# A change to a kernel

A Trainium2 kernel in raw Bass. Each change is traced through the code before it is run; then its result is given, and at the end why.

## The inputs

From the reference program:

~~~python
kernel_name = 'mk_macaron_d1_jaxref_r4_a535d3'
~~~

The reference program's inputs, by name, type and shape:

~~~text
L0_attn_x: float32 [1, 4096, 256]
L0_attn_WQ: float32 [16, 16, 256]
L0_attn_WK: float32 [16, 16, 256]
L0_attn_WV: float32 [16, 16, 256]
L0_attn_WO: float32 [16, 256, 16]
L0_ffn_W_exp: float32 [256, 1024]
L0_ffn_b_exp: float32 [1024]
L0_ffn_up_weights: float32 [10, 512, 2, 2]
L0_ffn_up_bias: float32 [1024]
L0_ffn_down_weights: float32 [10, 512, 2, 2]
L0_ffn_W_con: float32 [1024, 256]
L0_ffn_b_con: float32 [256]
L0_ffn_down_bias: float32 [256]
~~~

## The kernel

This version passes the check below. Parts that the changes do not touch are left out, as marked.

~~~python
import concourse.bass as bass
from concourse import mybir
from contextlib import ExitStack
f32 = mybir.dt.float32
f32r = mybir.dt.float32r
i32 = mybir.dt.int32
bf16 = mybir.dt.bfloat16
ALU = mybir.AluOpType
ACT = mybir.ActivationFunctionType
AX = mybir.AxisListType
S, D, H, DH = 4096, 256, 16, 16
HID, STAGES = 1024, 10
P = 128
TILE = 512
NT = S // TILE
NB = S // P
BT = TILE // P
DK = D // P
HB = HID // P
INNER = 7
DV = DH + 1
PARTS = 2
GROUPS = 3
NEXT = 64
SC = GROUPS * DH
SM = SC + PARTS
EPS = 1e-5
RSQRT_BITS = 0x5F3759DF
ORDER = [5, 4, 3, 2, 1, 0, 6, 7]
RANK = {j: ORDER.index(j) for j in ORDER}
CH = [(j, c) for j in ORDER for c in range(j, -1, -1)]
NCH = len(CH)
# ... lines 33 to 39 stand in the diff
       for j in range(NT)]
MX0_START = [sum(len(m) for m in MX0[:j]) for j in range(NT)]
H_AHEAD = 6
# ... lines 43 to 52 stand in the diff
def place(j):
    return (j + 2) % NT
W_LEN = w_offset(INNER)
MU_ORDER = (0, 2, 1, 3)
def program(nc, x, w_exp_t, up_w, outer, down_w, w_con, b_con, down_b, wq, wk, wv, wo, out):
    ctx = ExitStack()
    with ctx:
        def sb(name, shape, dt=f32):
            return ctx.enter_context(nc.sbuf_tensor(name, shape, dt))
        def sem(name):
            return ctx.enter_context(nc.semaphore(name))
        X = sb("X", [P, NB, D])
        OA = sb("OA", [P, NB, D])
        V = sb("V", [P, NB, H, DV])
# ... lines 67 to 73 stand in the diff
        WQ, WK, WO = (sb(n, [P, DK, D]) for n in ("WQ", "WK", "WO"))
        XN = sb("XN", [P, BT, D])
        XTH, XTL = (sb(n, [P, DK, TILE]) for n in ("XTH", "XTL"))
        X2 = sb("X2", [P, PARTS, DK, TILE])
        X2H, X2L = X2[:, 0, :, :], X2[:, 1, :, :]
        W2 = sb("W2", [P, PARTS, 3, DK, D])
        WH, WL = W2[:, 0, :, :, :], W2[:, 1, :, :, :]
        G = PG
# ... lines 82 to 100 left out
        MXP = sb("MXP", [P, NB, NT])
# ... lines 102 to 104 left out
        PS = ctx.enter_context(nc.psum_tensor("PS", [P, 8 * 512], f32))
        def bank(b, n=512):
            return PS[:, b * 512:b * 512 + n]
# ... lines 108 to 115 left out
        def turn_bank(kind, i):
            return 2 + TURNS.index((kind, i)) % 2
        def before_in_bank(kind, i):
            n = TURNS.index((kind, i))
            return TURNS[n - 2] if n >= 2 else None
        GH, GL = (t[:, :].rearrange("p (b t) -> p b t", b=HB) for t in (KT, QT))
        MDH = W2[:, :, :, :, :].rearrange("p a w k d -> p (a w k d)")[:, 0:HB * D].rearrange("p (b d) -> p b d", b=HB)
        MDL = X2[:, :, :, :].rearrange("p a k t -> p (a k t)").rearrange("p (b d) -> p b d", b=HB)
        CK, CQ, NK, NQ = KT[0:NEXT, :], QT[0:NEXT, :], KT[NEXT:P, :], QT[NEXT:P, :]
        oa = OA[:, :, :].rearrange("p a b -> p (a b)")
        vv = V[:, :, :, :].rearrange("p a b c -> p (a b c)")
# ... lines 127 to 132 stand in the diff
            return dict(w=w, a=[t[:, a:a + HID], t[:, a + HID:a + 2 * HID]])
        FOLD_A = 2 * HB * (D + 1)
        FU, FD = fold_scratch(oa), fold_scratch(vv)
        V_TAIL = NB * H * DV - DK * D
        WV = vv[:, V_TAIL:V_TAIL + DK * D].rearrange("p (k d) -> p k d", k=DK)
        BW = D + 1
        WE = g_[:, 0:HB * BW].rearrange("p (b d) -> p b d", b=HB)
        WC = MD
        T0 = oa[:, 0:HB * BW].rearrange("p (b d) -> p b d", b=HB)
        T1 = oa[:, HB * BW:2 * HB * BW].rearrange("p (b d) -> p b d", b=HB)
        TT = oa[:, FOLD_A + HID:FOLD_A + HID + HB * BW].rearrange("p (b d) -> p b d", b=HB)
        AT = oa[:, FOLD_A:FOLD_A + HID]
# ... lines 145 to 148 left out
        const_rdy, dve_seq, pool_seq = sem("const_rdy"), sem("dve_seq"), sem("pool_seq")
        in_up, in_down = ([sem(f"{n}{s}") for s in range(INNER)] for n in ("in_up", "in_down"))
        in_we, in_wc, in_d, in_proj, in_bias = (
            sem(n) for n in ("in_we", "in_wc", "in_d", "in_proj", "in_bias"))
        x_in = [sem(f"x_in{t}") for t in range(NT)]
        a_up, a_down = sem("a_up"), sem("a_down")
        fold_ps, mix_a, mix_v, mu_ps, mu_ev, mu_low, xt_high = (
            sem(n) for n in ("fold_ps", "mix_a", "mix_v", "mu_ps", "mu_ev", "mu_low", "xt_high"))
        at_ps, at_ev, md_ps, md_ev, gb_rdy, ob_rdy = (
            sem(n) for n in ("at_ps", "at_ev", "md_ps", "md_ev", "gb_rdy", "ob_rdy"))
        bns_done, ln_step, var_rdy, std_rdy = sem("bns_done"), sem("ln_step"), sem("var_rdy"), sem("std_rdy")
        xn_rdy, tr_ps, xt_rdy, xb_rdy = sem("xn_rdy"), sem("tr_ps"), sem("xt_rdy"), sem("xb_rdy")
        ot_rdy, x2_half = sem("ot_rdy"), sem("x2_half")
        w_high, w_low, x2_high, x2_rdy = sem("w_high"), sem("w_low"), sem("x2_high"), sem("x2_rdy")
        os_out = [sem(f"os_out{i}") for i in range(O_BUFFERS)]
        ld_o = [sem(f"ld_o{i}") for i in range(2)]
        h_ps, gelu_done, y_ps, y_ev = sem("h_ps"), sem("gelu_done"), sem("y_ps"), sem("y_ev")
        qk_ps, hi_done, parts_done = (
            sem(n) for n in ("qk_ps", "hi_done", "parts_done"))
        parts_out = [sem(f"parts_out{i}") for i in range(4)]
        v_ps, v_ev = sem("v_ps"), sem("v_ev")
        att_init = sem("att_init")
# ... lines 171 to 186 stand in the diff
            return 2 * t + 2 if t < NT - 1 else 2 * NT - 1
        def seq_f2(k):
            return 2 * NT + k
        def tile_at(k):
            return ORDER[k]
# ... lines 192 to 195 left out
        Y_W0, Y_LAST = NT, 3 * NT - 1
# ... lines 197 to 229 left out
        def mix_steps(down):
            order = (9, 8, 7) if down else (7, 8, 9)
            wt = DD if down else DU
            for k, s in enumerate(order):
                t = 2 ** (s - INNER)
                for b in range(HB):
# ... lines 236 to 238 left out
                    yield k, b, b & ~t, b | t, wt[:, s - INNER, pb, ia:ia + 1], wt[:, s - INNER, pb, ib:ib + 1]
        def mix_src(down, k, b):
            if k == 0:
                return wc_block(b) if down else bank(b, BW)
            w = D if down else BW
            return (T0, T1)[k % 2][:, b, 0:w]
        def mix_dst(down, k, b):
# ... lines 246 to 267 stand in the diff
            w = dst[:, w_offset(s):w_offset(s + 1)]
            if n < 32:
                eng.dma_start(w, rows.unsqueeze(1).to_broadcast([P // n, n, HB * 2 * n])).then_inc(sig, 16)
            else:
# ... lines 272 to 275 left out
        def _(sp):
            for w in range(4):
                sp.sem_inc(parts_out[w], 16)
            for s in range(0, INNER, 2):
                inner_weights(sp, up_w, FU["w"], s, in_up[s])
            for t in range(NT):
                sp.dma_start(X[:, t * BT:(t + 1) * BT, :], x_v[t]).then_inc(x_in[t], 16)
                if t == 1:
                    sp.dma_start(WE[:, :, :], w_exp_t.rearrange("(b p) d -> p b d", p=P)).then_inc(in_we, 16)
                    for s in range(INNER):
                        inner_weights(sp, down_w, FD["w"], s, in_down[s])
                    sp.dma_start(WC[:, :, :], w_con.rearrange("(b p) d -> p b d", p=P)).then_inc(in_wc, 16)
                    sp.wait_ge(in_wc, 16)
            for b, d in ((b_con, OB[:, :]), (down_b, OB2)):
                sp.dma_start(d, b.rearrange("(o d) -> o d", o=1).to_broadcast([P, D])).then_inc(in_bias, 16)
            for d, w in ((WQ, wq), (WK, wk), (WV, wv), (WO, wo)):
                sp.dma_start(d[:, :, :], w.rearrange("(k p) n -> p k n", p=P)).then_inc(in_proj, 16)
# ... lines 293 to 301 left out
            def load_m(i):
                g = i % 2
                sp.wait_ge(mt_ev, i + 1)
                half = NB // 2
                c0 = (1 - g) * (S // 2)
                for to, sig in ((CQ, m_ld[g]), (NQ, m_ld_n[g])) if i >= 2 * (H - 1) else ((CQ, m_ld[g]),):
                    rows = to[SC:SM, c0:c0 + S // 2].rearrange("a (b q t) -> a b q t", b=half, q=BT)
                    for q in range(BT):
                        sp.dma_start(rows[:, :, q, :], MT[g][q * Q32:(q + 1) * Q32, :]).then_inc(sig, 16)
# ... lines 311 to 315 left out
            def load_sums(k):
                j = tile_at(k)
                q = (H - 1) * NT + k
                sp.wait_ge(os_out[q % O_BUFFERS], 16 * (q // O_BUFFERS + 1))
                if k >= 2:
                    sp.wait_ge(ot_rdy, k - 1)
                ts = slice(j * TILE, (j + 1) * TILE)
                for i in range(DK):
                    hs = slice(i * P // DH, (i + 1) * P // DH)
                    sp.dma_start(OT[k % 2][:, i, :], o_parts[hs, 0:DH, ts]).then_inc(ld_o[k % 2], 16)
                    sp.dma_start(SUMS[k % 2][:, i, :], o_parts[hs, DH:DV, ts].to_broadcast([P // DH, DH, TILE])
                                 ).then_inc(ld_o[k % 2], 16)
            for t in range(NT):
                for w in range(4):
                    sp.wait_ge(parts_done, t * 4 + w + 1 + FREE_QK)
                    dst = scratch["q" if w < 2 else "k"][:, (w % 2) * P:(w % 2 + 1) * P, t * TILE:(t + 1) * TILE]
                    sp.dma_start(dst.rearrange("a p t -> p a t"), SP3[w][:, :, :]
                                 ).then_inc(parts_out[w], 16)
                    if w == 1:
                        if t == NT - 1:
                            load_m(0)
                        sp.wait_ge(parts_out[0], 16 * (t + 2))
                        load_q(NQ, 0, t, ld_nq[t])
                        load_q(CQ, 0, t, ld_cq[t])
                if t == 0:
                    sp.wait_ge(att_init, 1)
                sp.wait_ge(parts_out[2], 16 * (t + 2))
                load_k(NK, 0, t, ld_nk[t])
# ... lines 344 to 352 stand in the diff
                    sp.wait_ge(mx_ps, max(h * NMX + BT * (n + 1), AHEAD * BT))
                    sp.sem_inc(passed[3], 1)
                    if j == NT - 1:
                        load_k(NK, h + 1, c, ld_nk[c])
                    if c == 0:
                        load_q(NQ, h + 1, j, ld_nq[j])
# ... lines 359 to 365 stand in the diff
                    if c == 0:
                        load_q(CQ, h + 1, j, ld_cq[j])
                for h, j in tile_ended(s - 2):
                    store_sums(h, j)
                for h, j in tile_ended(s - 3):
                    if h == H - 1 and RANK[j] < 2:
                        load_sums(RANK[j])
            out_v = out.rearrange("(t b p) d -> t p b d", p=P, b=BT)
            for k in range(NT):
# ... lines 375 to 377 left out
                sp.wait_ge(y_ev, ((y_f2(k) if k < NT - 1 else Y_LAST) + 1) * BT + FREE_Y)
                sp.dma_start(out_v[t], X[:, tile_blocks(t), :]).then_inc(out_done, 16)
            sp.wait_ge(out_done, 16 * NT)
            for g in range(2):
                sp.wait_ge(m_ld[g], 16 * BT * H)
                sp.wait_ge(m_ld_n[g], 16 * BT)
        @block.gpsimd
        def _(pool):
            seq = [0]
            def link(ins):
                seq[0] += 1
                ins.then_inc(pool_seq, 1)
                pool.wait_ge(pool_seq, seq[0])
            link(nc.gpsimd.memset(ident[:, :], 0.0))
            nc.gpsimd.affine_select(out=ident[:, :], in_=ident[:, :], compare_op=ALU.not_equal, fill=1.0, base=0,
                                    pattern=[[-1, P]], channel_multiplier=1).then_inc(const_rdy, 1)
            link(nc.gpsimd.memset(MASK[:, :], 0.0))
            nc.gpsimd.affine_select(out=MASK[:, :], in_=MASK[:, :], compare_op=ALU.is_ge, fill=-1e30, base=3 * P,
                                    pattern=[[-1, TILE + 3 * P]], channel_multiplier=1).then_inc(const_rdy, 1)
            pool.wait_ge(const_rdy, 2)
            nc.gpsimd.memset(NK[NEXT // 2:NEXT, :], 1.0)
            nc.gpsimd.memset(CK[NEXT // 2:NEXT, :], 1.0).then_inc(att_init, 1)
            pool.wait_ge(att_init, 1)
            inner_product(nc.gpsimd, FD, link, in_down)
            pool.sem_inc(a_down, 1)
            def add_bias(t, n):
                pool.wait_ge(xn_rdy, n + 1)
                nc.gpsimd.tensor_tensor(X[:, tile_blocks(t), :], X[:, tile_blocks(t), :],
                                        OB[:, :].unsqueeze(1).to_broadcast([P, BT, D]), ALU.add).then_inc(xb_rdy, 1)
            pool.wait_ge(ob_rdy, 1)
            for t in range(NT):
# ... lines 409 to 440 stand in the diff
                    nc.gpsimd.tensor_tensor(GL[:, b, :].bitcast(f32r), G[:, b, :], GH[:, b, :], ALU.subtract
                                            ).then_inc(gl_rdy, 1)
            for k in range(NT):
                add_bias(tile_at(k), k + 2 * NT)
                low_hidden(k)
        @block.scalar
        def _(act):
            act.sem_inc(gelu_done, FREE_H)
            act.sem_inc(v_ev, FREE_V)
# ... lines 450 to 457 left out
            def mix_a_side(down, stages, blocks=range(HB)):
                for k, b, ia, ib, wa, wb in mix_steps(down):
# ... lines 460 to 465 left out
                    nc.scalar.activation(TT[:, b, 0:D if down else BW], mix_src(down, k, ia), ACT.Copy,
                                         scale=wa).then_inc(mix_a, 1)
# ... lines 468 to 485 left out
            def take_md():
# ... lines 487 to 489 left out
                for i in range(4):
                    act.wait_ge(md_ps, i + 1)
                    nc.scalar.activation(MD[:, 2 * i:2 * i + 2, :].rearrange("p a b -> p (a b)"), bank(5 + i % 3), ACT.Copy,
                                         scale=0.5).then_inc(md_ev, 1)
# ... lines 494 to 503 left out
            def take_v(t, blocks=range(BT)):
                for b in blocks:
                    act.wait_ge(v_ps, t * BT + b + 1)
                    nc.scalar.activation(V[:, t * BT + b, :, 0:DH],
                                         y_bank(b).rearrange("p (h v) -> p h v", v=DH), ACT.Copy
                                         ).then_inc(v_ev, 1)
            for t in range(NT + 1):
                if t == NT:
# ... lines 512 to 517 left out
                    nc.scalar.activation(X2H[:, 1, :].bitcast(f32r), bank(1), ACT.Copy).then_inc(x2_half, 1)
# ... lines 519 to 525 left out
                elif t < NT:
# ... lines 527 to 531 left out
                if t == 0:
                    take_md()
                    high_weights()
                    std(1, slice(0, NB - 2 * BT))
# ... lines 536 to 564 stand in the diff
                gelus(k + NT, y_f2(k) - 1)
                std(k + NT + 3, slice(0, BT))
            act.wait_ge(gl_rdy, (NT - 1) * HB)
            gelus(2 * NT - 1, Y_LAST)
        @block.vector
        def _(dve):
            seq = [0]
            def link(ins):
                seq[0] += 1
                ins.then_inc(dve_seq, 1)
                dve.wait_ge(dve_seq, seq[0])
            dve.sem_inc(y_ev, FREE_Y)
            dve.sem_inc(parts_done, FREE_QK)
            dve.sem_inc(mx_red, FREE_MX)
            nc.vector.memset(MXP[:, :, :], -3e38)
            inner_product(nc.vector, FU, link, in_up)
            dve.sem_inc(a_up, 1)
            def stats(t, b):
                nc.vector.bn_stats(BNS[:, block_at(t, b), :].rearrange("p o s -> p (o s)"),
                                   X[:, block_at(t, b), :].rearrange("p o d -> p (o d)")).then_inc(bns_done, 1)
# ... lines 585 to 590 left out
            def finish_stats(k, cols, w, done, before_std=None, here=False):
# ... lines 592 to 594 left out
                L = [LN[:, i, 0:w] for i in range(4)]
# ... lines 596 to 607 left out
                if here:
# ... lines 609 to 612 left out
                    for n in range(3):
                        link(nc.vector.tensor_tensor(L[0], r, r, ALU.mult))
                        link(nc.vector.scalar_tensor_tensor(L[1], L[0], -0.5, v, ALU.mult, ALU.mult))
                        last = nc.vector.scalar_tensor_tensor(r, L[1], 1.5, r, ALU.add, ALU.mult)
# ... lines 617 to 623 left out
            def normalize(dst, t, before):
                if before is not None:
                    dve.wait_ge(tr_ps, before)
                for b in range(BT):
                    last = nc.vector.tensor_scalar(
# ... lines 629 to 665 left out
            def projected_parts_last(t):
                dve.wait_ge(tr_ps, seq_p(t) + 1)
                nc.vector.tensor_copy(X2H[:, 0, :].bitcast(f32r), bank(0)).then_inc(x2_high, 1)
# ... lines 669 to 679 left out
            def low_weights():
                for n, i in enumerate(MU_ORDER):
                    cols = slice((i % 2) * 512, (i % 2 + 1) * 512)
                    dve.wait_ge(mu_ev, n + 1)
                    nc.vector.tensor_tensor(MUL[:, i // 2, cols].bitcast(f32r), bank(2 + n), MU[:, i // 2, cols],
                                            ALU.subtract).then_inc(mu_low, 1)
            def split_step(g, grp, k):
                i = 2 * g + grp
                nb = NB // 2
# ... lines 689 to 696 stand in the diff
                    dve.wait_ge(m_step, i * 3 + k)
                    if k == 1:
                        ins = nc.vector.tensor_copy(mp[0].bitcast(f32r), r)
                    elif k == 2:
                        ins = nc.vector.tensor_tensor(mp[1].bitcast(f32r), r, mp[0], ALU.subtract)
                    else:
                        ins = nc.vector.transpose(MT[grp][:, :], MP[:, grp, :, :].rearrange("p a b -> p (a b)"))
                ins.then_inc(m_step if k < 3 else mt_ev, 1)
            def residual_block(t, y, b, beside=()):
                for item in beside:
# ... lines 707 to 709 left out
                nc.vector.tensor_tensor(xb, y_bank(b, y), xb, ALU.add).then_inc(y_ev, 1)
            def residual_stats(t, y):
                for b in range(BT):
                    dve.wait_ge(y_ev, y * BT + b + 1 + FREE_Y)
                    stats(t, b)
            def low_parts(t, beside):
                for w in range(4):
                    u = t * 4 + w
                    dve.wait_ge(hi_done, u + 1)
                    nc.vector.tensor_tensor(SP3[w][:, 1, :].bitcast(f32r), bank(turn_bank("qk", u)), SP3[w][:, 0, :],
                                            ALU.subtract).then_inc(parts_done, 1)
# ... lines 721 to 723 left out
            def maximum0(j, i):
                n, qs = MX0[j][i]
                maximum(MX0_START[j] + i, n, qs)
            def maximum(seq, n, qs, b=None):
                j, c = CH[n]
                b = 4 + qs % 2 if b is None else b
                dve.wait_ge(mx_ps, seq + 1)
                dst = MXP[:, BT * place(j) + qs, c:c + 1]
                if j == c:
                    w = (qs + 1) * P
                    s = bank(b, w)
                    dve.sem_inc(passed[1], 1)
                    nc.vector.tensor_tensor_reduce(out=s, in0=s, in1=MASK[:, 3 * P - qs * P:3 * P - qs * P + w],
                                                   scale=1.0, scalar=-3e38, op0=ALU.add, op1=ALU.max,
                                                   accum_out=dst).then_inc(mx_red, 1)
                else:
                    nc.vector.tensor_reduce(dst, bank(b), AX.X, ALU.max).then_inc(mx_red, 1)
            for t in range(NT + 1):
# ... lines 742 to 778 left out
                if t < NT:
# ... lines 780 to 782 left out
                    for b in range(BT):
                        residual_block(t, t, b, beside_y(late, soon, t, b))
                        if t:
                            dve.wait_ge(y_ev, t * BT + b + 1 + FREE_Y)
                            stats(t, b)
                        if t == 0 and b == 1:
                            finish_stats(1, slice(2 * BT, NB), NB - 2 * BT, NB)
                            low_projections()
                            dve.wait_ge(at_ps, 2)
                            dve.wait_ge(w_low, 3)
                            nc.vector.memset(V[:, :, :, DH:DV], 1.0)
                    if t == 0:
# ... lines 795 to 807 stand in the diff
                link(nc.vector.reciprocal(sums[:, :, :], sums[:, :, :]))
                nc.vector.tensor_tensor(XT2B[:, :, :], ot[:, :, :], sums[:, :, :], ALU.mult).then_inc(ot_rdy, 1)
            def projected(k, y):
# ... lines 811 to 814 left out
                finish_stats(k + NT + 2, tile_blocks(t), BT, 2 * NB + k * BT + BT, here=k == 0)
            scaled(0)
            projected(0, Y_W0)
# ... lines 818 to 820 left out
            nc.vector.tensor_tensor(MDL.bitcast(f32r), MD[:, :, :], MDH, ALU.subtract).then_inc(mdl_rdy, 1)
# ... lines 822 to 833 left out
            for b in range(BT):
                residual_block(tile_at(NT - 1), Y_LAST, b)
        @block.tensor
# ... lines 837 to 843 stand in the diff
            for b in range(HB):
                mm(bank(b, BW), AU[:, b * P:(b + 1) * P], WE[:, b, :], start=True, stop=True).then_inc(fold_ps, 1)
            pe.wait_ge(mix_v, HB)
            def transposes(src, src_rdy, n, seq):
                pe.wait_ge(src_rdy, n + 1)
                if not (isinstance(seq, int) and seq == 0):
                    pe.wait_ge(xt_rdy, seq)
                for k in range(DK):
                    for b in range(BT):
                        last = nc.tensor.transpose(bank(tr_bank(seq) + k)[:, b * P:(b + 1) * P],
                                                   src[:, b, k * P:(k + 1) * P], ident[:, :])
                last.then_inc(tr_ps, 1)
            def turn_free(kind, i):
                before = before_in_bank(kind, i)
                if before and before[0] == "h":
                    pe.wait_ge(gelu_done, before[1] + 1 + FREE_H)
                elif before:
                    pe.wait_ge(parts_done, before[1] + 1 + FREE_QK)
            def fold_down():
                pe.wait_ge(a_down, 1)
                for i in range(2):
                    for k in range(4):
                        b = 4 * i + k
                        last = nc.tensor.transpose(PS[:, (6 + i) * 512 + k * P:(6 + i) * 512 + (k + 1) * P],
                                                   AD[:, b * P:(b + 1) * P], ident[:, :])
                    last.then_inc(at_ps, 1)
                pe.wait_ge(at_ev, 2)
                pe.wait_ge(mix_v, 6 * HB)
                for i in range(4):
                    if i == 3:
                        pe.wait_ge(md_ev, 1)
                    for k in range(2):
                        b = 2 * i + k
                        last = mm(bank(5 + i % 3)[:, k * D:(k + 1) * D], AT[:, b * P:(b + 1) * P],
                                  T1[:, b, 0:D], start=True, stop=True)
                    last.then_inc(md_ps, 1)
            def up_block(b, dst, beside=()):
                for k in range(DK):
                    for w, x in ((MU, XTH), (MU, XTL), (MUL, XTH)):
                        last = mm(dst, w[:, k, b * P:(b + 1) * P].bitcast(f32r), x[:, k, :].bitcast(f32r),
# ... lines 884 to 888 left out
            def v_blocks(t, behind_v, beside=()):
                pe.wait_ge(xt_rdy, seq_p(t) + 1)
                for b in range(BT):
# ... lines 892 to 901 left out
                    for k in range(DK):
                        high, low = WH[:, 2, k, :], WL[:, 2, k, :]
                        for i, (x, wt) in enumerate(((X2H, high), (X2H, low), (X2L, high))):
                            last = mm(y_bank(b), x[:, k, cols].bitcast(f32r), wt.bitcast(f32r),
                                      start=(k == 0 and i == 0), stop=(k == DK - 1 and i == 2))
                    last.then_inc(v_ps, 1)
            def y_block(b, lhs, rhs, nk, beside=(), y=None):
                for k in range(nk):
                    last = mm(y_bank(b, y), lhs[:, k, b * P:(b + 1) * P], rhs[:, k, :],
# ... lines 911 to 914 left out
                last.then_inc(y_ps, 1)
            def maximum0(j, i):
                seq = MX0_START[j] + i
# ... lines 918 to 923 left out
                pe.wait_ge(mx_red, seq + 1)
                maximum(seq, *MX0[j][i], lower=i % 2 == 1)
            def maximum(seq, n, qs, b=None, lower=False):
                j, c = CH[n]
                w = (qs + 1) * P if j == c else TILE
# ... lines 929 to 941 stand in the diff
                for k in range(4):
                    last = nc.tensor.transpose(bank(2 + n)[:, k * P:(k + 1) * P],
                                               T1[:, (i % 2) * 4 + k, (i // 2) * P:(i // 2 + 1) * P], ident[:, :])
                last.then_inc(mu_ps, 1)
            for t in range(NT + 1):
# ... lines 947 to 960 left out
                if t:
# ... lines 962 to 968 left out
                    for w in range(4):
# ... lines 970 to 972 left out
                        for k in range(DK):
# ... lines 974 to 976 left out
                            for i, (wt, x) in enumerate(((high, X2H), (high, X2L), (low, X2H))):
                                last = mm(bank(turn_bank("qk", u)), wt.bitcast(f32r), x[:, k, :].bitcast(f32r),
# ... lines 979 to 993 left out
                if t < NT:
                    pe.wait_ge(gelu_done, t * HB + HB + FREE_H)
                    if t == 0:
                        pe.wait_ge(md_ev, 4)
                    for b in range(BT):
                        if b < 2 and 0 < t < NT - 1:
                            pe.wait_ge(v_ev, (t - 1) * BT + b + 3 + FREE_V)
                        elif b < 2 and t == NT - 1:
                            pe.wait_ge(v_ev, (t - 1) * BT + FREE_V)
# ... lines 1003 to 1005 left out
                        y_block(b, G, MD, HB, beside_y(late, soon, t, b))
                if t == NT - 1:
                    v_blocks(t - 1, False)
# ... lines 1009 to 1094 stand in the diff
                    pe.wait_ge(y_ev, y * BT + b + 1)
                    cols = slice(b * P, (b + 1) * P)
                    for i in range(HB):
                        if b == 0:
                            pe.wait_ge(gl_rdy, k * HB + i + 1)
                        for w, g in ((MDH, GH), (MDL, GH), (MDH, GL)):
                            last = mm(y_bank(b, y), g[:, i, cols].bitcast(f32r), w[:, i, :].bitcast(f32r),
                                      start=(i == 0 and w is MDH and g is GH), stop=(i == HB - 1 and g is GL))
                    last.then_inc(y_ps, 1)
            def up2(k):
                pe.wait_ge(xt_rdy, seq_f2(k) + 1)
# ... lines 1106 to 1112 stand in the diff
                pe.wait_ge(ot_rdy, k + 2)
                y_blocks(y_w(k + 1), range(BT), XT2B, WO, DK)
                if k == 0:
                    pe.wait_ge(mdl_rdy, 1)
# ... lines 1117 to 1158 left out
~~~

## The check

Each version is built for the chip and then run in the instruction-level simulator with its race detector on. The run must end, and the outputs must be finite and agree with the reference within bounds. A version can fail by a data race, a semaphore race, a deadlock, NaN or inf, wrong values, a read of memory that it has not written, or a refusal by the build. The simulator fills memory that was never written with NaN and refuses most reads of bytes that still belong to an earlier tile.

## Change 1, to the kernel above

~~~diff
--- before.py
+++ after.py
@@ -33,7 +33,16 @@
 LAST = {j: max(n for n, (a, _) in enumerate(CH) if a == j) for j in range(NT)}
 NMX = NCH * BT
 AHEAD = 23
-SLOT_N = H * NCH + 1
+UNITS = [(j, c, k) for j, c in CH for k in range(BT)]
+NU = len(UNITS)
+UNIT_N = H * NU
+GROUP = 3
+GROUP_N = UNIT_N // GROUP + 1
+VALUES_BEHIND = 3
+FINAL_BEHIND = 3
+S_BANKS = 3
+P_BUFFERS = 8
+C_BUFFERS = 5
 K_FIRST = {c: min(n for n, (_, a) in enumerate(CH) if a == c) for c in range(NT)}
 FIRST_ROWS = 4
 MX0 = [[(CH.index((j, c)), qs) for c in range(j, -1, -1) for qs in range(BT) if CH.index((j, c)) < AHEAD]
@@ -43,10 +52,11 @@
 MX0_FIRST = (BT - 1) * BT
 LAST_LEFT = len(MX0[NT - 2]) - 4
 SLICE = 2 * 16
-WO_AT, XT_AT = 18, 28
+COPIED = frozenset(m for m in range(NU) if m % 6 == 1)
+WO_AT, XT_AT = (24, 25, 26, 28), 37
 O_BUFFERS = 3
 Q32 = 32
-MAX_BANKS = (4, 5, 7)
+MAX_BANKS = (4, 5, 7, 3)
 O_BANK = 6
 def w_offset(s):
     return 2 * HB * (2 ** s - 1)
@@ -67,7 +77,7 @@
         KT = sb("KT", [P, S])
         QT = sb("QT", [P, S])
         PG = sb("PG", [P, HB, TILE])
-        PB = [[PG[:, 4 * i + 2 * k:4 * i + 2 * k + 2, :] for k in range(2)] for i in range(2)]
+        PB = [PG[:, i, :] for i in range(P_BUFFERS)]
         VH = sb("VH", [P, NB, DV])
         MU, MUL = sb("MU", [P, DK, HID]), sb("MUL", [P, DK, HID])
         MD = sb("MD", [P, HB, D])
@@ -127,6 +137,8 @@
         g_ = G[:, :, :].rearrange("p a b -> p (a b)")
         def wide(i):
             return oa[:, i * DK * TILE:(i + 1) * DK * TILE].rearrange("p (k t) -> p k t", k=DK)
+        COPY = [oa[:, 5 * DK * TILE + i * TILE:5 * DK * TILE + (i + 1) * TILE] for i in range(C_BUFFERS)]
+        FOLD = oa[:, NB * D - 256:NB * D]
         OT, SUMS, XT2B = [wide(i) for i in range(2)], [wide(2 + i) for i in range(2)], wide(4)
         def fold_scratch(t):
             w, a = t[:, 0:W_LEN], FOLD_A
@@ -171,16 +183,14 @@
         ld_ck, ld_cq, ld_nk, ld_nq = ([sem(f"ld_{n}{t}") for t in range(NT)] for n in ("ck", "cq", "nk", "nq"))
         m_ld = [sem("m_ld0"), sem("m_ld1")]
         m_ld_n = [sem("m_ld_n0"), sem("m_ld_n1")]
-        st_ps = [sem("st_ps0"), sem("st_ps1")]
-        exp_done = [sem("exp_done0"), sem("exp_done1")]
-        masked = [sem("masked0"), sem("masked1")]
-        pv_done = sem("pv_done")
+        st_ps, exp_done, masked, pv_done = sem("st_ps"), sem("exp_done"), sem("masked"), sem("pv_done")
+        mx_copied, fold_step, mx_folded = sem("mx_copied"), sem("fold_step"), sem("mx_folded")
         vh_rdy = [sem(f"vh_rdy{t}") for t in range(NT)]
         mx_ps, mx_red, m_step, mt_ev = (sem(n) for n in ("mx_ps", "mx_red", "m_step", "mt_ev"))
         os_ev, out_done = sem("os_ev"), sem("out_done")
         mdh_rdy, mdl_rdy, gl_rdy = sem("mdh_rdy"), sem("mdl_rdy"), sem("gl_rdy")
         passed = [sem(f"passed_{e}") for e in ("pool", "dve", "pe", "sp")]
-        FREE_Y, FREE_H, FREE_QK, FREE_V, FREE_MX, FREE_PB = 2, 4, 4, 2, 2, 2
+        FREE_Y, FREE_H, FREE_QK, FREE_V, FREE_MX = 2, 4, 4, 2, 2
         def seq_f(t):
             return 2 * t - 1 if t else 0
         def seq_p(t):
@@ -246,22 +256,51 @@
             w = D if down else BW
             return (T1, T0)[k % 2][:, b, 0:w]
         O_SUM = bank(O_BANK, P)
+        MX_AHEAD = AHEAD * BT
+        MX_UNITS = UNIT_N - MX_AHEAD
+        def unit(u):
+            h, i = divmod(u, NU)
+            return h, i // BT, *UNITS[i]
+        def group_units(g):
+            return range(GROUP * g, min(GROUP * (g + 1), UNIT_N))
+        def ends_tile(u):
+            _, _, _, c, k = unit(u)
+            return c == 0 and k == BT - 1
+        VALUES_IN, first = [], 0
+        for g in range(GROUP_N):
+            last = min(GROUP * (g + 1) - VALUES_BEHIND, UNIT_N) if g < GROUP_N - 1 else UNIT_N
+            stop = next((u + 1 for u in range(first, last) if ends_tile(u)), last)
+            VALUES_IN.append(range(first, stop))
+            first = stop
         def tile_ended(n):
             h, n = divmod(n, NCH)
             return [(h, j) for j in range(NT) if 0 <= h < H and LAST[j] == n]
-        def split_slot(i):
+        def item(u):
+            return u + MX_AHEAD
+        def copied(u):
+            _, _, j, c, _ = unit(item(u))
+            return u < MX_UNITS and j != c and item(u) % NU in COPIED
+        def items_in(g):
+            return [u for u in group_units(g) if u < MX_UNITS]
+        def finals_in(g):
+            return [u for u in items_in(g - FINAL_BEHIND) if copied(u)] if g >= FINAL_BEHIND else []
+        COPY_N = {u: n for n, u in enumerate(u for u in range(MX_UNITS) if copied(u))}
+        COPIES = list(COPY_N)
+        RED_N = {}
+        for g in range(GROUP_N):
+            for u in finals_in(g) + [u for u in items_in(g) if not copied(u)]:
+                RED_N[u] = MX_AHEAD + FREE_MX + len(RED_N) + 1
+        def split_items(i):
             h, grp = divmod(i, 2)
-            return h * NCH + (NCH - 1 if grp else LAST[ORDER[FIRST_ROWS - 1]]) - AHEAD + 1
-        def splits_in(n):
-            return [i for i in range(1, 2 * H) if split_slot(i) == n]
-        def slot_items(n):
-            if n + AHEAD < H * NCH:
-                for qs in range(BT):
-                    yield "max", (n + AHEAD) * BT + qs
-        SLOTS = [i for n in range(SLOT_N) for i in slot_items(n)]
-        SLOT_OF = {item: u for u, item in enumerate(SLOTS)}
-        def slot_bank(kind, i):
-            return MAX_BANKS[SLOT_OF[kind, i] % 3]
+            first, last = (LAST[ORDER[FIRST_ROWS - 1]] + 1) * BT if grp else 0, NU if grp else (
+                LAST[ORDER[FIRST_ROWS - 1]] + 1) * BT
+            return [h * NU + m - MX_AHEAD for m in range(first, last) if h * NU + m >= MX_AHEAD]
+        def split_group(i):
+            return split_items(i)[-1] // GROUP + 1
+        def splits_in(g):
+            return [(i, k) for i in range(1, 2 * H) for k in range(4) if split_group(i) + k // GROUP == g]
+        def mx_bank(u):
+            return MAX_BANKS[u % len(MAX_BANKS)]
         def inner_weights(eng, src, dst, s, sig):
             n = 2 ** s
             rows = src[s].rearrange("a e -> (a e)").rearrange("(g x) -> g x", x=HB * 2 * n)
@@ -344,9 +383,12 @@
                 load_k(CK, 0, t, ld_ck[t])
             for w in (1, 3):
                 sp.wait_ge(parts_out[w], 16 * (NT + 1))
+            def split_slot(i):
+                return (split_group(i) + 2) * GROUP // BT
             for s in range(-AHEAD, H * NCH + 3):
-                for i in splits_in(s - 1):
-                    load_m(i)
+                for i in range(1, 2 * H):
+                    if split_slot(i) == s - 1:
+                        load_m(i)
                 h, n = divmod(s + AHEAD, NCH)
                 j, c = CH[n] if h < H - 1 else (0, 1)
                 if j == NT - 1 or c == 0:
@@ -359,7 +401,7 @@
                 h, n = divmod(s, NCH)
                 j, c = CH[n] if 0 <= h < H - 1 else (0, 1)
                 if j == NT - 1 or c == 0:
-                    sp.wait_ge(st_ps[1], h * NCH + n + 1)
+                    sp.wait_ge(st_ps, (h * NCH + n + 1) * BT)
                     sp.sem_inc(passed[3], 1)
                     if j == NT - 1:
                         load_k(CK, h + 1, c, ld_ck[c])
@@ -409,32 +451,46 @@
                 add_bias(t, seq_f(t))
             def copy_v(h, c):
                 if h:
-                    pool.wait_ge(pv_done, (h - 1) * NCH + CH.index((NT - 1, c)) + 1 + FREE_PB)
+                    pool.wait_ge(pv_done, (h - 1) * NU + (CH.index((NT - 1, c)) + 1) * BT)
                     pool.sem_inc(passed[0], 1)
                 nc.gpsimd.tensor_copy(VH[:, c * BT:(c + 1) * BT, :],
                                       V[:, c * BT:(c + 1) * BT, h, :]).then_inc(vh_rdy[c], 1)
-            def masks(h, j):
-                n = CH.index((j, j))
-                for half in range(2):
-                    pool.wait_ge(exp_done[half], h * NCH + n + 2)
+            def mask(u):
+                _, _, j, c, kb = unit(u)
+                if j == c:
+                    pool.wait_ge(exp_done, u + 1)
                     pool.sem_inc(passed[0], 1)
-                    for k in range(2):
-                        kb = 2 * half + k
-                        tri = PB[n % 2][half][:, k, kb * P:(kb + 1) * P]
-                        nc.gpsimd.affine_select(out=tri, in_=tri, compare_op=ALU.is_ge, fill=0.0, base=0,
-                                                pattern=[[1, P]], channel_multiplier=-1
-                                                ).then_inc(masked[half], 1)
+                    tri = PB[u % P_BUFFERS][:, kb * P:(kb + 1) * P]
+                    nc.gpsimd.affine_select(out=tri, in_=tri, compare_op=ALU.is_ge, fill=0.0, base=0,
+                                            pattern=[[1, P]], channel_multiplier=-1).then_inc(masked, 1)
+            def fold(u):
+                n = COPY_N[u]
+                c = COPY[n % C_BUFFERS]
+                pool.wait_ge(mx_copied, n + 1)
+                d = FOLD
+                for k, w in enumerate((256, 128)):
+                    nc.gpsimd.tensor_tensor(d[:, 0:w], c[:, w:2 * w], c[:, 0:w], ALU.subtract).then_inc(fold_step, 1)
+                    pool.wait_ge(fold_step, 3 * n + 2 * k + 1)
+                    last = nc.gpsimd.scalar_tensor_tensor(c[:, 0:w], d[:, 0:w], 0.0, c[:, 0:w], ALU.max, ALU.add)
+                    if k == 0:
+                        last.then_inc(fold_step, 1)
+                        pool.wait_ge(fold_step, 3 * n + 2)
+                last.then_inc(mx_folded, 1)
+            def copies_v_in(g):
+                for u in group_units(g - 2) if g >= 2 else ():
+                    h, _, j, c, k = unit(u)
+                    if j == NT - 1 and k == BT - 1 and h < H - 1:
+                        copy_v(h + 1, c)
             pool.wait_ge(v_ev, NT * BT + FREE_V)
             for c in ORDER:
                 copy_v(0, c)
-            for h in range(H):
-                for j in ORDER:
-                    masks(h, j)
-                    if j == ORDER[0] and h:
-                        copy_v(h, 0)
-                if h < H - 1:
-                    for c in range(NT - 1, 0, -1):
-                        copy_v(h + 1, c)
+            for g in range(GROUP_N):
+                for u in group_units(g):
+                    mask(u)
+                for u in items_in(g):
+                    if copied(u):
+                        fold(u)
+                copies_v_in(g)
             def low_hidden(k):
                 for b in range(HB):
                     pool.wait_ge(gelu_done, (k + NT) * HB + b + 1 + FREE_H)
@@ -536,29 +592,38 @@
                     nc.scalar.activation(SQRT_FIRST[:, :], ident[:, 0:1], ACT.Gelu)
                 if t and t != NT - 1:
                     take_v(t - 1)
-            act.sem_inc(exp_done[0], 1)
-            act.sem_inc(exp_done[1], 1)
-            def exps(h, n):
-                j, c = CH[n]
-                act.wait_ge(pv_done, h * NCH + n + 1)
-                for half in range(2):
-                    q0 = 2 * P if j == c and half else 0
-                    act.wait_ge(st_ps[half], h * NCH + n + 1)
-                    nc.scalar.activation(
-                        PB[n % 2][half][:, :, q0:TILE],
-                        PS[:, half * 1024:half * 1024 + 1024].rearrange("p (k q) -> p k q", k=2)[:, :, q0:TILE],
-                        ACT.Exp, scale=1.0 / DH ** 0.5).then_inc(exp_done[half], 1)
-            def take_sums(h, j):
-                act.wait_ge(pv_done, h * NCH + LAST[j] + 1 + FREE_PB)
+            for w in range(1, 4):
+                act.wait_ge(parts_out[w], 16 * (NT + 1))
+            def exponential(u):
+                _, _, j, c, k = unit(u)
+                q0 = P * k if j == c else 0
+                if u >= P_BUFFERS:
+                    act.wait_ge(pv_done, u - P_BUFFERS + 1)
+                act.wait_ge(st_ps, u + 1)
+                nc.scalar.activation(PB[u % P_BUFFERS][:, q0:TILE], bank(u % S_BANKS)[:, q0:TILE],
+                                     ACT.Exp, scale=1.0 / DH ** 0.5).then_inc(exp_done, 1)
+            def copy_maxima(u):
+                n = COPY_N[u]
+                if n >= C_BUFFERS:
+                    act.wait_ge(mx_red, RED_N[COPIES[n - C_BUFFERS]])
+                act.wait_ge(mx_ps, item(u) + 1)
+                nc.scalar.activation(COPY[n % C_BUFFERS], bank(mx_bank(u)), ACT.Copy).then_inc(mx_copied, 1)
+            def take_sums(u):
+                h, _, j, _, _ = unit(u)
+                act.wait_ge(pv_done, u + 1)
                 q = h * NT + RANK[j]
                 if q >= O_BUFFERS:
                     act.wait_ge(os_out[q % O_BUFFERS], 16 * (q // O_BUFFERS))
                 nc.scalar.activation(OS[q % O_BUFFERS][:, :], O_SUM, ACT.Copy).then_inc(os_ev, 1)
-            for n in range(H * NCH + 1):
-                if n < H * NCH:
-                    exps(*divmod(n, NCH))
-                for h, j in tile_ended(n - 1):
-                    take_sums(h, j)
+            for g in range(GROUP_N):
+                for u in group_units(g):
+                    exponential(u)
+                for u in items_in(g):
+                    if copied(u):
+                        copy_maxima(u)
+                for u in VALUES_IN[g]:
+                    if ends_tile(u):
+                        take_sums(u)
             for k in range(NT - 1):
                 if k:
                     act.wait_ge(gl_rdy, k * HB)
@@ -689,8 +754,8 @@
                 r = NEGM[:, :]
                 mp = [MP[:, grp, a, :] for a in range(PARTS)]
                 if k == 0:
-                    ready = NMX if grp else (LAST[ORDER[FIRST_ROWS - 1]] + 1) * BT if g else AHEAD * BT
-                    dve.wait_ge(mx_red, g * NMX + ready + FREE_MX)
+                    ready = max(RED_N[u] for u in split_items(i)) if i else MX_AHEAD + FREE_MX
+                    dve.wait_ge(mx_red, ready)
                     ins = nc.vector.tensor_reduce(r, MXP[:, (1 - grp) * nb:(2 - grp) * nb, :], AX.X, ALU.max,
                                                   negate=True)
                 else:
@@ -795,13 +860,21 @@
                         residual_stats(t, t)
             dve.wait_ge(v_ev, NT * BT + FREE_V)
             nc.vector.memset(O_SUM, 0.0).then_inc(att_init, 1)
-            for n in range(SLOT_N):
-                for qs in range(BT):
-                    if n + AHEAD < H * NCH:
-                        m = (n + AHEAD) * BT + qs
-                        maximum(m, (n + AHEAD) % NCH, qs, slot_bank("max", m))
-                    for i in splits_in(n):
-                        split_step(*divmod(i, 2), qs)
+            def final_maximum(u):
+                _, n, j, c, qs = unit(item(u))
+                dve.wait_ge(mx_folded, COPY_N[u] + 1)
+                nc.vector.tensor_reduce(MXP[:, BT * place(j) + qs, c:c + 1], COPY[COPY_N[u] % C_BUFFERS][:, 0:128],
+                                        AX.X, ALU.max).then_inc(mx_red, 1)
+            for g in range(GROUP_N):
+                for u in finals_in(g):
+                    final_maximum(u)
+                steps = splits_in(g)
+                for u in group_units(g):
+                    if u < MX_UNITS and not copied(u):
+                        _, n, _, _, qs = unit(item(u))
+                        maximum(item(u), n, qs, mx_bank(u))
+                    for i, k in steps[u % GROUP:u % GROUP + 1]:
+                        split_step(*divmod(i, 2), k)
             def scaled(k):
                 dve.wait_ge(ld_o[k % 2], 16 * 2 * DK * (k // 2 + 1))
                 ot, sums = OT[k % 2], SUMS[k % 2]
@@ -837,7 +910,6 @@
         def _(pe):
             mm = nc.tensor.matmul
             pe.sem_inc(y_ps, 1)
-            pe.sem_inc(pv_done, FREE_PB)
             pe.wait_ge(a_up, 1)
             pe.wait_ge(in_we, 16)
             AU, AD = FU["a"][A_FINAL], FD["a"][A_FINAL]
@@ -929,13 +1001,16 @@
                 q, k = (CQ, CK) if lower else (NQ, NK)
                 mm(bank(4 + qs % 2 if b is None else b, w), q[0:SC, (BT * place(j) + qs) * P:(BT * place(j) + qs + 1) * P].bitcast(f32r),
                    k[0:SC, c * TILE:c * TILE + w].bitcast(f32r), start=True, stop=True).then_inc(mx_ps, 1)
-            def slot_free(kind, i):
-                u = SLOT_OF[kind, i]
+            def bank_free(u):
+                before = u - len(MAX_BANKS)
                 if u < 2:
-                    pe.wait_ge(mx_red, AHEAD * BT - 1 + u + FREE_MX)
-                elif u > 2:
-                    _, k = SLOTS[u - 3]
-                    pe.wait_ge(mx_red, k + 1 + FREE_MX)
+                    pe.wait_ge(mx_red, MX_AHEAD - 1 + u + FREE_MX)
+                elif u == 2:
+                    pe.wait_ge(v_ev, NT * BT + FREE_V)
+                elif before >= 0 and copied(before):
+                    pe.wait_ge(mx_copied, COPY_N[before] + 1)
+                elif before >= 0:
+                    pe.wait_ge(mx_red, RED_N[before])
             transposes(XN, xn_rdy, seq_f(0), seq_f(0))
             for n, i in enumerate(MU_ORDER):
                 pe.wait_ge(mix_v, 2 * HB + 4 * (i % 2) + 4)
@@ -1009,86 +1084,72 @@
             pe.wait_ge(parts_done, 4 * NT + FREE_QK)
             pe.wait_ge(att_init, 1)
             pe.wait_ge(const_rdy, 2)
-            def scores(h, n, half):
-                j, c = CH[n]
-                if half == 0 and c == j:
+            def scores(u):
+                h, n, j, c, k = unit(u)
+                if k == 0 and c == j:
                     pe.wait_ge(ld_cq[j], h * SLICE + SLICE)
-                if half == 0 and n == K_FIRST[c]:
+                if k == 0 and n == K_FIRST[c]:
                     pe.wait_ge(ld_ck[c], h * SLICE + SLICE)
                 for g in range(2):
-                    if half == 0 and c == j and j == ORDER[g * FIRST_ROWS]:
+                    if k == 0 and c == j and j == ORDER[g * FIRST_ROWS]:
                         pe.wait_ge(m_ld[g], (h + 1) * 16 * BT)
-                q0 = 2 * P if j == c and half else 0
-                last_slots = h * NCH + n >= H * NCH - AHEAD
-                if half == 0 and h * NCH + n == H * NCH - AHEAD:
+                q0 = P * k if j == c else 0
+                alone = u >= MX_UNITS
+                if u == MX_UNITS:
                     pe.wait_ge(m_ld_n[0], 16 * BT)
-                if half == 0 and last_slots and c == j and j == ORDER[FIRST_ROWS]:
+                if alone and k == 0 and c == j and j == ORDER[FIRST_ROWS]:
                     pe.wait_ge(m_ld_n[1], 16 * BT)
-                pe.wait_ge(exp_done[half], h * NCH + n + 1)
-                for k in range(2):
-                    kb = c * BT + 2 * half + k
-                    kt, qt = (NK, NQ) if last_slots and k else (CK, CQ)
-                    last = mm(PS[:, (2 * half + k) * 512 + q0:(2 * half + k + 1) * 512], kt[0:SM, kb * P:(kb + 1) * P].bitcast(f32r),
-                              qt[0:SM, place(j) * TILE + q0:(place(j) + 1) * TILE].bitcast(f32r), start=True, stop=True)
-                last.then_inc(st_ps[half], 1)
-            def values(h, n, half):
-                j, c = CH[n]
+                if u >= S_BANKS:
+                    pe.wait_ge(exp_done, u - S_BANKS + 1)
+                kb = c * BT + k
+                kt, qt = (NK, NQ) if alone and u % 2 else (CK, CQ)
+                mm(bank(u % S_BANKS)[:, q0:TILE], kt[0:SM, kb * P:(kb + 1) * P].bitcast(f32r),
+                   qt[0:SM, place(j) * TILE + q0:(place(j) + 1) * TILE].bitcast(f32r),
+                   start=True, stop=True).then_inc(st_ps, 1)
+            def values(u):
+                h, n, j, c, kb = unit(u)
                 if j == c:
-                    q = h * NT + RANK[j]
-                    if half == 0:
-                        pe.wait_ge(os_ev, q)
-                    pe.wait_ge(masked[half], 2 * q + 2)
+                    if kb == 0:
+                        pe.wait_ge(os_ev, h * NT + RANK[j])
+                    pe.wait_ge(masked, (h * NT + RANK[j]) * BT + kb + 1)
                 else:
-                    pe.wait_ge(exp_done[half], h * NCH + n + 2)
-                if n == K_FIRST[c] and half == 0:
+                    pe.wait_ge(exp_done, u + 1)
+                if n == K_FIRST[c] and kb == 0:
                     pe.wait_ge(vh_rdy[c], h + 1)
-                for k in range(2):
-                    kb = 2 * half + k
-                    for qs in range(kb if j == c else 0, BT):
-                        last = mm(O_SUM[qs * Q32:qs * Q32 + DV, :], VH[:, c * BT + kb, :],
-                                  PB[n % 2][half][:, k, qs * P:(qs + 1) * P],
-                                  start=(j == c and kb == 0), stop=(c == 0 and kb == (qs if j == c else BT - 1)))
-                if half:
-                    last.then_inc(pv_done, 1)
+                for qs in range(kb if j == c else 0, BT):
+                    last = mm(O_SUM[qs * Q32:qs * Q32 + DV, :], VH[:, c * BT + kb, :],
+                              PB[u % P_BUFFERS][:, qs * P:(qs + 1) * P],
+                              start=(j == c and kb == 0), stop=(c == 0 and kb == (qs if j == c else BT - 1)))
+                last.then_inc(pv_done, 1)
             def y_blocks(y, blocks, lhs, rhs, nk):
                 for b in blocks:
                     pe.wait_ge(y_ev, y * BT + b + 1)
                     y_block(b, lhs, rhs, nk, y=y)
-            def ahead_maximum(n, qs):
-                if n + AHEAD < H * NCH:
-                    h, k = divmod(n + AHEAD, NCH)
-                    j, c = CH[k]
+            def ahead_maximum(u):
+                if u < MX_UNITS:
+                    h, n, j, c, qs = unit(item(u))
                     if qs == 0 and c == j:
                         pe.wait_ge(ld_nq[j], h * SLICE + SLICE)
-                    if qs == 0 and k == K_FIRST[c]:
+                    if qs == 0 and n == K_FIRST[c]:
                         pe.wait_ge(ld_nk[c], h * SLICE + SLICE)
-                    seq = (n + AHEAD) * BT + qs
-                    slot_free("max", seq)
-                    maximum(seq, k, qs, slot_bank("max", seq))
-            for n in range(SLOT_N):
-                ahead_maximum(n, 0)
-                if n < H * NCH:
-                    scores(*divmod(n, NCH), 0)
-                if n == 1:
+                    bank_free(u)
+                    maximum(item(u), n, qs, mx_bank(u))
+            for g in range(GROUP_N):
+                for u in group_units(g):
+                    scores(u)
+                    ahead_maximum(u)
+                if g == 1:
                     pe.wait_ge(att_init, 2)
-                ahead_maximum(n, 1)
-                if n:
-                    values(*divmod(n - 1, NCH), 0)
-                if n == 0:
-                    pe.wait_ge(v_ev, NT * BT + FREE_V)
-                ahead_maximum(n, 2)
-                if n < H * NCH:
-                    scores(*divmod(n, NCH), 1)
-                ahead_maximum(n, 3)
-                if n:
-                    values(*divmod(n - 1, NCH), 1)
-                b = n - (H - 1) * NCH - WO_AT
-                if 0 <= b < BT:
-                    if b == 0:
-                        pe.wait_ge(mx_red, H * NMX + FREE_MX)
-                        pe.wait_ge(ot_rdy, 1)
-                    y_blocks(Y_W0, (b,), XT2B, WO, DK)
-                if n == (H - 1) * NCH + XT_AT:
+                for u in VALUES_IN[g]:
+                    values(u)
+                last_head = g - (H - 1) * NU // GROUP
+                for b in range(BT):
+                    if last_head == WO_AT[b]:
+                        if b == 0:
+                            pe.wait_ge(mx_red, H * NMX + FREE_MX)
+                            pe.wait_ge(ot_rdy, 1)
+                        y_blocks(Y_W0, (b,), XT2B, WO, DK)
+                if last_head == XT_AT:
                     transposes(XN, xn_rdy, 2 * NT, seq_f2(0))
             def y2_blocks(k, y, blocks):
                 for b in blocks:
@@ -1106,7 +1167,7 @@
                 for b in range(HB):
                     pe.wait_ge(gelu_done, (k + NT) * HB + b + 1)
                     up_block(b, bank(2 + b % 4))
-            pe.wait_ge(exp_done[1], H * NCH + 1)
+            pe.wait_ge(exp_done, UNIT_N)
             pe.wait_ge(os_ev, H * NT)
             for k in range(NT - 1):
                 up2(k)
~~~

### Trace

1. The diff, hunk by hunk.
 - Constants: units of one key block (NU = 144, UNIT_N = 2304), groups of 3 (GROUP_N = 769), COPIED, WO_AT/XT_AT in groups, MAX_BANKS (4, 5, 7, 3).
 - PB becomes eight 512-wide slices of PG. COPY (five 512-wide buffers) and FOLD (256) are carved from `oa`.
 - Semaphores: st_ps, exp_done and masked become single; mx_copied, fold_step and mx_folded are new; FREE_PB goes.
 - Helpers: VALUES_IN, COPY_N, RED_N, split_group, mx_bank.
 - SP: `split_slot`, st_ps wait. Pool: per-unit mask, fold, copy_v. Act: exponential, copy_maxima, take_sums. DVE: final_maximum, split timing. PE: bank_free, scores, values, loop.

2. Memory in `oa`. It holds 32*256 = 8192 elements. COPY starts at 5*2*512 = 5120 and ends at 7680; FOLD is 7936..8192. OT, SUMS and XT2B end at 5120, so nothing printed overlaps. What else aliases the tail (SP3, possibly) is in lines left out. Act waits `parts_out[w]` at 16*(NT+1) for w = 1..3 before its first copy, the final total of the DMAs reading those parts. Pool's FOLD write comes behind `mx_copied`, hence behind the same waits.

3. PB ring. `exponential(u)` waits pv_done >= u-7, which is values(u-8), the last reader of slot u%8. For a diagonal unit act writes from q0 = 128k, the mask touches columns kb*128..+128, and values reads only qs >= kb. No unwritten column is read. masked counts 4 per tile: (h*8+RANK)*4+kb+1 matches pool's order.

4. Score banks 0..2: scores(u) waits exp_done >= u-2, which is exponential(u-3). The first three have no wait, but the PE has passed the parts_done total, and bank 0..1 evacuations precede those parts through xt/x2 data.

5. Maxima banks. u=0,1 use banks 4,5 and wait mx_red 91+2 and 92+2, the last prologue reductions in those banks. u=2 uses bank 7 and waits for all v_ev. u=3 uses bank 3 with no wait: is it free? Bank 3 belonged to turn_bank and to the MU transposes; the full parts_done and gelu_done waits came earlier on the PE. From u=4 the wait is on u-4, mx_copied if act evacuates it, otherwise RED_N. Closed.

6. RED_N against DVE order. The dictionary is filled per group with finals first and then uncopied items; the DVE loop calls `final_maximum` for all finals, then maxima. The length is taken before insertion, so the first entry is 92+2+0+1 = 95, the 93rd reduction plus FREE_MX = 2. The total reaches H*NMX+2, which the PE awaits at last_head 24. The last item is unit 2211 in group 737, its finals are over by 740, and the PE is at 720+24 = 744. Consistent.

7. Can a split wait for a final that comes later on the same DVE queue? For grp 1, the last item is m=143, u = 144h+51, group 48h+17, so the split is at 48h+18. The last copied item is m=139 (139%6 = 1, n=34, off-diagonal), u = 144h+47, group 48h+15, final at 48h+18. Finals run first in the group, so it is met exactly. For grp 0: last m=71, u=144h-21, group 48h-7, split 48h-6; copied m=67, u=144h-25, group 48h-9, final 48h-6. Also met, with no slack.

8. Loading M. For i=2h, split_slot = (48h-4)*3//4 = 36h-3, so load_m runs at s = 36h-2, and the PE needs m_ld[0] at slot 36h. Earlier SP waits reach at most st_ps of slot 36h-3. For i=2h+1, s = 36h+16 and the PE needs it at slot 36h+18. For i=31, s=556; the last head's stores and load_sums before it concern slots 545 and 550 only. The PE waits at group 744 for unit 2232; DVE finishes that split in 739. Overwriting CQ rows is behind mt_ev, which follows mx_ps from the same stretch, hence the scores of the previous head. No cycle.

9. Values. Group 0 has last = 0, empty; group 1 is units 0..2, after att_init 2. At a tile end the range stops, and act's take_sums for the same group waits pv_done; the next tile's first values waits os_ev and comes a group later. Group 768 takes the remaining units to 2303, an end. Exponentials of group g need values up to 3g-6, issued by group g-1. No cycle.

10. Copy chain. Act's copy n waits for the final reduction of copy n-5, about ten groups back. Pool's fold steps are 3n+1, 3n+2, 3n+3 for three increments per fold; every read after write, cross-core or not, has a wait. max(b-a,0)+a is the maximum up to rounding, enough for a softmax shift used in both numerator and sum. The operands are SBUF only, legal for GpSimd; the Trainium skill's GPSIMD reference bars PSUM there, and act does the PSUM read.

11. Does the next fold's write of FOLD race with the last `scalar_tensor_tensor` reading it? No semaphore separates them. The GPSIMD reference page says core k serves partitions 16k..16k+15 of every instruction and starts N+1 after finishing its share of N. Both touch the same partitions per core, so the write follows the read.

12. copy_v(h+1, c) waits pv_done for unit (7,c), k=3, before rewriting VH; pool runs it two groups late and vh_rdy for c=5 is needed first at the next head's unit 0, whose values come 12 or more units after (7,5). Closed. Last-head `alone` scores use NK/NQ after m_ld_n waits, and the ones rows come from the pool memset.

13. Semaphore count: three pairs become single (-3) and three are added (+3). Each new semaphore has one incrementing engine, in order.

14. Weighing: nothing printed fails. The riskiest new accesses are the copies in the tail of `oa`, closed by the parts_out waits as far as the printed lines show, and the unfenced reuse of FOLD, closed by per-core order. The no-slack split in step 7 also holds. The forecast is a pass, with residual doubt over the hidden aliases.

Verdict before the run: it passes the check (chance of passing: 76 in 100).

### Result

The version was refused by the build.

~~~text
ValueError: I-2664: Engine Pool is invalid for TensorScalarPtr instruction. Must be DVE. A scalar_tensor_tensor runs only on the Vector engine (DVE), and the compiler refuses the program. Use nc.vector.scalar_tensor_tensor
  line 1217, in kernel: program(nc, *ins, out)
  line 426, in program: @block.gpsimd
  line 492, in _: fold(u)
  line 474, in fold: last = nc.gpsimd.scalar_tensor_tensor(c[:, 0:w], d[:, 0:w], 0.0, c[:, 0:w], ALU.max, ALU.add)
~~~

## Trying a fix

The message refuses one instruction for its engine: `nc.gpsimd.scalar_tensor_tensor` in `fold` builds a TensorScalarPtr on Pool, and that operation runs only on DVE. Change 1 added the line; step 10 of the trace checked memory and waits, not the opcode. It computes max(d, 0) + c, so the repair supplies a `tensor_scalar` clamp and a `tensor_tensor` add on Pool, where the change put the folding. The add reads the clamp's output, so `fold_step` rises by 5 per fold, three in round 0 and two in round 1. A second slip waits behind it: the change's helper `item` is called in the Vector block, where a left-out line likely binds the same name to a tuple, as `residual_block` does in `for item in beside`. The helper therefore becomes `max_item` at every printed use, since the Tensor block could shadow it too.

~~~diff
--- before.py
+++ after.py
@@ -276,9 +276,9 @@
             h, n = divmod(n, NCH)
             return [(h, j) for j in range(NT) if 0 <= h < H and LAST[j] == n]
-        def item(u):
+        def max_item(u):
             return u + MX_AHEAD
         def copied(u):
-            _, _, j, c, _ = unit(item(u))
-            return u < MX_UNITS and j != c and item(u) % NU in COPIED
+            _, _, j, c, _ = unit(max_item(u))
+            return u < MX_UNITS and j != c and max_item(u) % NU in COPIED
         def items_in(g):
             return [u for u in group_units(g) if u < MX_UNITS]
@@ -471,9 +471,11 @@
                 for k, w in enumerate((256, 128)):
                     nc.gpsimd.tensor_tensor(d[:, 0:w], c[:, w:2 * w], c[:, 0:w], ALU.subtract).then_inc(fold_step, 1)
-                    pool.wait_ge(fold_step, 3 * n + 2 * k + 1)
-                    last = nc.gpsimd.scalar_tensor_tensor(c[:, 0:w], d[:, 0:w], 0.0, c[:, 0:w], ALU.max, ALU.add)
+                    pool.wait_ge(fold_step, 5 * n + 3 * k + 1)
+                    nc.gpsimd.tensor_scalar(d[:, 0:w], d[:, 0:w], 0.0, None, ALU.max).then_inc(fold_step, 1)
+                    pool.wait_ge(fold_step, 5 * n + 3 * k + 2)
+                    last = nc.gpsimd.tensor_tensor(c[:, 0:w], d[:, 0:w], c[:, 0:w], ALU.add)
                     if k == 0:
                         last.then_inc(fold_step, 1)
-                        pool.wait_ge(fold_step, 3 * n + 2)
+                        pool.wait_ge(fold_step, 5 * n + 3)
                 last.then_inc(mx_folded, 1)
             def copies_v_in(g):
@@ -607,5 +609,5 @@
                 if n >= C_BUFFERS:
                     act.wait_ge(mx_red, RED_N[COPIES[n - C_BUFFERS]])
-                act.wait_ge(mx_ps, item(u) + 1)
+                act.wait_ge(mx_ps, max_item(u) + 1)
                 nc.scalar.activation(COPY[n % C_BUFFERS], bank(mx_bank(u)), ACT.Copy).then_inc(mx_copied, 1)
             def take_sums(u):
@@ -862,5 +864,5 @@
             nc.vector.memset(O_SUM, 0.0).then_inc(att_init, 1)
             def final_maximum(u):
-                _, n, j, c, qs = unit(item(u))
+                _, n, j, c, qs = unit(max_item(u))
                 dve.wait_ge(mx_folded, COPY_N[u] + 1)
                 nc.vector.tensor_reduce(MXP[:, BT * place(j) + qs, c:c + 1], COPY[COPY_N[u] % C_BUFFERS][:, 0:128],
@@ -872,6 +874,6 @@
                 for u in group_units(g):
                     if u < MX_UNITS and not copied(u):
-                        _, n, _, _, qs = unit(item(u))
-                        maximum(item(u), n, qs, mx_bank(u))
+                        _, n, _, _, qs = unit(max_item(u))
+                        maximum(max_item(u), n, qs, mx_bank(u))
                     for i, k in steps[u % GROUP:u % GROUP + 1]:
                         split_step(*divmod(i, 2), k)
@@ -1128,5 +1130,5 @@
             def ahead_maximum(u):
                 if u < MX_UNITS:
-                    h, n, j, c, qs = unit(item(u))
+                    h, n, j, c, qs = unit(max_item(u))
                     if qs == 0 and c == j:
                         pe.wait_ge(ld_nq[j], h * SLICE + SLICE)
@@ -1134,5 +1136,5 @@
                         pe.wait_ge(ld_nk[c], h * SLICE + SLICE)
                     bank_free(u)
-                    maximum(item(u), n, qs, mx_bank(u))
+                    maximum(max_item(u), n, qs, mx_bank(u))
             for g in range(GROUP_N):
                 for u in group_units(g):
~~~

The refused opcode is gone, and each round computes the same expression. The waits run 5n+1 to 5n+5 against five increments, each ordered on one engine. The name `max_item` should meet no block-local binding. The build may still refuse the `tensor_scalar` maximum on Pool. No simulation has run, so a race in the tail of `oa`, in FOLD or in the first use of bank 3 may still show; the traced waits argue against one. Chance of passing: 66 in 100.

The patched version failed with a data race.

~~~text
RaceCondition: Single-core race (core 0)
WRITE(OA) without proper synchronization with prior op READ(OA) which is Pool instruction #43, but this WRITE is only synchronized with Pool instructions through #42.
Prior Instruction I-2672 :  PL TensorTensor wait:S[fold_step]>=5 out=[dt.float32@OA_set+5120:[[8192, 128], [1, 128]]] in=[dt.float32@OA_set+7936:[[8192, 128], [1, 128]], dt.float32@OA_set+5120:[[8192, 128], [1, 128]]] op=AluOpType.add  update:S[mx_folded]++1
Current Instruction I-2674 :  PL TensorTensor wait:S[mx_copied]>=2 out=[dt.float32@OA_set+7936:[[8192, 128], [1, 256]]] in=[dt.float32@OA_set+5888:[[8192, 128], [1, 256]], dt.float32@OA_set+5632:[[8192, 128], [1, 256]]] op=AluOpType.subtract  update:S[fold_step]++1
~~~

### A second try, on top of the first

The build now passes, so the opcode and the shadowed name are gone; the run shows the fault they hid. The prior instruction is the last add of fold 0 (wait `fold_step` >= 5): it reads FOLD at OA+7936, writes the copy at 5120 and raises `mx_folded`. The current one is the first subtract of fold 1, which waits only for `mx_copied` >= 2 and writes FOLD, 256 columns from 7936. The last add raises no `fold_step`, so Pool never waits for its own Pool instruction #43. Step 11 of the trace found this reuse without a semaphore and excused it by the order within a core; the check asks for a wait. Change 1 brought it in with a single FOLD. Pool must wait until `mx_folded` counts the n earlier folds before it writes FOLD again. Inside a fold the second subtract already waits for the first add.

~~~diff
--- before.py
+++ after.py
@@ -468,4 +468,6 @@
                 c = COPY[n % C_BUFFERS]
                 pool.wait_ge(mx_copied, n + 1)
+                if n:
+                    pool.wait_ge(mx_folded, n)
                 d = FOLD
                 for k, w in enumerate((256, 128)):
~~~

Fold n now writes FOLD only after all n earlier folds have completed. Pool alone raises `mx_folded`, in order, and all n increments belong to instructions in front of the wait, so it adds no deadlock and no uncounted increment. The first write of FOLD went through without a report, which clears the tail for that write. Later accesses remain unproved: the other COPY slots, the score banks, the splits and the final stretch. Chance of passing: 77 in 100.

The patched version passed the check.

The run confirms both tries together: separate clamp and add, renamed helper, wait on `mx_folded`. The patched version was not run on a chip. The patch cures both reported faults. The first try said that the traced waits argued against a race; for FOLD no such wait existed. By the Trainium skill's GPSIMD reference, each core finishes its share of one instruction before it starts the next. Both instructions of the reported pair start at partition 0, so that order already covers the pair on a chip, and the added wait makes explicit the order that the check requires. It gives up the overlap of one fold's last add with the next fold's first subtract. Columns 7680 to 7936 of `oa`, unused as far as printed, could hold a second FOLD. The rename rests on a guess at left-out lines, and no printed run tests it alone. The second try speaks of "the shadowed name" as a fact, but neither the printed lines nor the messages show that the name was shadowed.

## Why change 1 failed

The deciding rule comes from the build's message: the fused operation belongs to the Vector engine. Where the operands lie and what the semaphores count play no part in that refusal. Before the change the printed Pool instructions were `memset`, `affine_select`, `tensor_copy` and `tensor_tensor`. The body of `inner_product`, which Pool also runs, is left out, but that version passed the build, so nothing in it broke the rule.

The refusal hid a second fault. The race detector wants a write to be ordered, by a wait or an explicit drain, behind an earlier read of the same bytes, also when both instructions are Pool's. The waits inside a fold give that order, but none led from a fold's last read of the scratch to the next fold's first write. Before the change Pool did not fold maxima and had no FOLD buffer, so this pair did not exist.

On a chip. The build refuses this version, so no program exists and nothing reaches a chip.

The trace in hindsight. Step 10 went wrong. It says "The operands are SBUF only, legal for GpSimd". It tested where the operands lie and never whether the engine accepts the instruction. The ban on PSUM that it cited says nothing about the opcode. Step 14 carries the error on: "nothing printed fails" is false, because the refused line is printed in the diff.

The printed code gave a warning. The printed calls outside `fold` are issued as `nc.vector`, for example `link(nc.vector.scalar_tensor_tensor(L[1], L[0], -0.5, v, ALU.mult, ALU.mult))`. Among the printed lines the fused form on Pool was therefore new, and it needed a check of its own.

Step 11 asked the right question about FOLD and saw that no semaphore separates the two folds. Its answer, per-core order, did not meet the check, which reported that pair as a race once the build went through. Step 14 repeats that answer.

Step 2 is wrong to say that nothing printed overlaps. `FOLD_A` is 4112, so `TT` covers elements 5136 to 7192 of `oa` and shares bytes with COPY, and `AT`, from 4112 to 5136, shares the first 16 elements of COPY. These are scratch of the weight preparation, so the question is one of order in time, which the step did not ask for them. No message reports a race there. Recounted, steps 6, 7 and 8 hold.

To carry over. When a change puts an instruction on an engine where the printed kernel never issues it, check that the engine accepts that instruction, apart from whether its operands' memory is legal. On Pool, a fused `scalar_tensor_tensor` is refused, while the separate `tensor_tensor` and `tensor_scalar` of the patched version were accepted. For a scratch that is used again, look also for the wait from its last read to its next write, even on one engine.
